# A change to a kernel

A Trainium2 kernel in raw Bass. Each change is traced through the code before it is run; then its result is given, and at the end why.

## The inputs

From the reference program:

~~~python
kernel_name = 'mk_decoder_postln_d4_seqx_r8_a9c818'
~~~

The reference program's inputs, by name, type and shape:

~~~text
x: float32 [16, 64, 128]
ctx_1024: float32 [16, 64, 128]
mask_BxSx1_ff1: float32 [16, 64, 1]
mask_BxS2_bk0: bool [16, 64]
mask_SxS2_bk1: bool [64, 64]
mask_Bx1xSxS2_ik1: int32 [16, 1, 64, 64]
L0_attn_Wq_w: float32 [128, 128]
L0_attn_Wq_b: float32 [128]
L0_attn_Wk_w: float32 [128, 128]
L0_attn_Wk_b: float32 [128]
L0_attn_Wv_w: float32 [128, 128]
L0_attn_Wv_b: float32 [128]
L0_attn_Wo_w: float32 [128, 128]
L0_attn_Wo_b: float32 [128]
L0_attn_Ww_w: float32 [16, 128]
L0_attn_Ww_b: float32 [16]
L0_attn_Wr_w: float32 [16, 128]
L0_attn_Wr_b: float32 [16]
L0_xattn_WQ: float32 [128, 128]
L0_xattn_bQ: float32 [128]
L0_xattn_WK: float32 [128, 128]
L0_xattn_bK: float32 [128]
L0_xattn_WV: float32 [128, 128]
L0_xattn_bV: float32 [128]
L0_xattn_WO: float32 [128, 128]
L0_xattn_bO: float32 [128]
L0_ffn_wqkv: float32 [2, 128, 1536]
L0_ffn_q_scale: float32 [2, 64]
L0_ffn_k_scale: float32 [2, 64]
L0_ffn_wo: float32 [2, 512, 128]
L0_ffn_ln_g: float32 [2, 128]
L0_ffn_ln_b: float32 [2, 128]
L0_ffn_w1: float32 [2, 128, 682]
L0_ffn_b1: float32 [2, 682]
L0_ffn_w2: float32 [2, 341, 128]
L0_ffn_b2: float32 [2, 128]
L1_attn_W_qkv: float32 [384, 128]
L1_xattn_Wq: float32 [128, 128]
L1_xattn_bq: float32 [128]
L1_xattn_Wk: float32 [128, 128]
L1_xattn_bk: float32 [128]
L1_xattn_Wv: float32 [128, 128]
L1_xattn_bv: float32 [128]
L1_xattn_Wo: float32 [128, 128]
L1_xattn_bo: float32 [128]
L1_ffn_scores: float32 [512, 8]
L1_ffn_expert_weights: float32 [512, 2]
L1_ffn_top_experts: int32 [512, 2]
L1_ffn_w1: float32 [128, 1024]
L1_ffn_w2: float32 [1024, 128]
L2_attn_W_in: float32 [128, 128]
L2_attn_b_in: float32 [128]
L2_attn_W_out: float32 [128, 128]
L2_attn_b_out: float32 [128]
L2_attn_decay: float32 []
L2_attn_mix: float32 []
L2_xattn_Wqkv: float32 [128, 384]
L2_xattn_bqkv: float32 [384]
L2_xattn_Wo: float32 [128, 128]
L2_xattn_bo: float32 [128]
L2_ffn_w_router: float32 [16, 128]
L2_ffn_gate_up_proj: float32 [16, 128, 512]
L2_ffn_down_proj: float32 [16, 256, 128]
L2_ffn_w_gate: float32 [256, 128]
L2_ffn_w_up: float32 [256, 128]
L2_ffn_w_down: float32 [128, 256]
L3_attn_W_q: float32 [128, 128]
L3_attn_W_k: float32 [128, 128]
L3_attn_W_v: float32 [128, 128]
L3_attn_W_o: float32 [128, 128]
L3_attn_b_o: float32 [128]
L3_attn_rel_emb: float32 [511, 8]
L3_xattn_Wq: float32 [128, 128]
L3_xattn_Wk: float32 [128, 128]
L3_xattn_Wv: float32 [128, 128]
L3_xattn_Wo: float32 [128, 128]
L3_ffn_Wg: float32 [8, 128]
L3_ffn_W1: float32 [8, 128, 512]
L3_ffn_b1: float32 [8, 512]
L3_ffn_W2: float32 [8, 512, 128]
L3_ffn_b2: float32 [8, 128]
~~~

## The kernel

This version passes the check below. Parts that the changes do not touch are left out, as marked.

~~~python
from contextlib import ExitStack
import numpy as np
import concourse.bass as bass
from concourse import mybir
ALU = mybir.AluOpType
ACT = mybir.ActivationFunctionType
F32 = mybir.dt.float32
I32 = mybir.dt.int32
U8 = mybir.dt.uint8
BF16 = mybir.dt.bfloat16
AX = mybir.AxisListType
P = 128
B, S = 16, 64
TOK = B * S
HALF = TOK // 2
NB = HALF // S
NT = HALF // P
MT = 2 * NT
MB = 2 * NB
# ... lines 20 to 24 left out
NE3, NF3 = 8, 512
ATT = ["x0", "a1", "x1", "x2", "a3", "x3"]
FIRST = [("Aw", 416), ("Ab", 416), ("ident", 128), ("blocks", 128), ("seq_of", 8), ("neghalf", 1)]
REST = [("Ao", 128), ("Abo", 128), ("par16", 2), ("par32", 2), ("pair16", 8), ("pair32", 16),
        ("causal", 64), ("down16", 16), ("down8", 8), ("cosq", 64), ("sinq", 64),
# ... lines 30 to 33 left out
for _l in range(2):
    REST += [(f"f{_l}.b1a", 3), (f"f{_l}.b1g", 3), (f"f{_l}.b2", 1), (f"f{_l}.g", 1), (f"f{_l}.b", 1),
# ... lines 36 to 42 stand in the diff
    EARLY += [(f"f{_l}.wqkv", 1536), (f"f{_l}.wo", 512), (f"f{_l}.w1", 2 * HID), (f"f{_l}.w2", 384)]
EARLY += [("g.w1", 1024), ("g.w2", 1024)]
# ... lines 45 to 60 left out
        for lag, step in enumerate(steps):
# ... lines 62 to 64 left out
LOCAL_BANK = {"q": (6,), "k": (1,), "tq": (5,), "tk": (4,), "sc": (3,), "v": (3,), "tp": (7,), "va": (0, 2), "out":
# ... lines 66 to 108 left out
def local_plan():
    rows, queue = {}, {}
# ... lines 111 to 120 left out
    for _ in rows:
        found = {}
        for step, ns in queue.items():
# ... lines 124 to 140 left out
        rank, start, n, step = min(picks, key=lambda p: p[1])
        engine, name = step.split(".")
        us, _, freed = rows[n, step]
# ... lines 144 to 147 left out
            for b in LOCAL_BANK[name]:
                held[b] = freed
# ... lines 150 to 156 stand in the diff
CHAIN_BANK = {"k": 4, "v": 7, "q": 4, "tu0": 3, "tu1": 3, "va0": 6, "va1": 7, "fo": 5, "y": 2, "x": 5, "in": 7, "up0":
              5, "up1": 2, "dn": 4, "lg": 0, "rk": 6}
CHAIN_RANK = {"pe.sc": 2.5, "pe.v": 9.5, "pe.tu": -5.0, "pe.rel": -11.0, "dve.mix": 6.0, "act.ex": 11.5, "pe.va": 3.0,
              "pe.y": -2.5, "pe.x": -0.5, "dve.re": 5.5, "pool.xb": 19.5, "dve.on": 0.5, "act.k": -9.0, "act.o": -8.0,
              "dve.v": -10.5, "pe.up": -13.0, "pool.ce": -1.0, "act.pt": -4.0, "pe.fo": -3.5, "act.up": 4.5,
              "act.rel": -2.0, "pe.in": -12.0, "act.in": 9.5, "pool.kv": -1.0, "act.q": -8.0, "act.x": -2.0,
              "act.out": -7.5, "pe.dn": -3.0, "dve.scan": -6.5, "pe.q": -1.5, "pe.k": -2.0, "dve.fi": -9.5, "pool.rs":
              2.0, "dve.sc": -6.5, "pe.lg": -2.5, "dve.e1": 1.5, "pe.rk": 5.0, "dve.e2": 14.0, "dve.sl": 10.5,
# ... lines 165 to 183 left out
def chain_rows(name, t, s_):
    rows = []
    if name in ATT:
        src = [] if name[0] == "x" else ["x"]
        if name == "x3":
            rows += [("pool.kv", 0, []), ("pe.q", 0, ["x"]), ("act.q", 0, ["pe.q"])]
        else:
            rows += [("pe.k", 0, src), ("act.k", 0, ["pe.k"]), ("pool.kv", 0, ["act.k"])]
# ... lines 192 to 198 stand in the diff
            if name not in ("a1", "x1"):
                rows.append(("pool.ce", h, ["dve.sc"]))
            rows += [("act.ex", h, ["dve.sc" if name in ("a1", "x1") else "pool.ce"]), ("pe.tu", h, ["act.ex"]),
                     ("act.pt", h, ["pe.tu"])]
        rows += [("pe.va", 0, ["act.pt", "dve.v"]), ("dve.on", 0, ["pe.va"])]
        if name == "x2" and s_ == 0:
            return rows
        rows += [("pe.fo", 0, ["dve.on"]), ("act.o", 0, ["pe.fo"]), ("pe.y", 0, ["act.o"])]
    elif name == "ema":
        rows += [("dve.mix", 0, ["x"]), ("pe.in", 0, ["dve.mix"]), ("act.in", 0, ["pe.in"]), ("dve.scan", 0, ["act.in"]),
                 ("pe.y", 0, ["dve.scan"])]
    elif name != "gelu" or t < NT:
        rows.append(("pe.y", 0, ["g"] if name == "gelu" else []))
    if name in BIASED:
        rows.append(("pool.xb", 0, ["normed"]))
    return rows + [("dve.re", 0, ["pe.y"] * (name != "gelu" or t < NT) + ["pool.xb"] * (name in BIASED) + ["x"] * (name == "gelu")),
                   ("pool.rs", 0, ["dve.re"]), ("dve.fi", 0, ["pool.rs"]), ("pe.x", 0, ["dve.fi"]), ("act.x", 0, ["pe.x"])]
# ... lines 216 to 222 stand in the diff
def tile_order(stages):
    own = [(k, name, t) for k, name in enumerate(stages) if name != "g" for t in range(MT)]
# ... lines 225 to 292 left out
    for _ in jobs:
# ... lines 294 to 341 left out
WIDE3 = 2 * NF3 + 4
# ... lines 343 to 347 left out
def decoder(nc, small, early, xperm, xtok, ctxT, mrow, mcol, mtok, pad_rows, att_rows, ik_rows, exw,
# ... lines 349 to 351 left out
    n_first = sum(n for _, n in FIRST)
    RAWS, VS_WIDE, VS_NARROW = 3, 6, 4
    slots_x = nc.dram_tensor("slots_x", (BLOCKS * P, P + 1), F32, kind="Internal").ap()
    back_y = nc.dram_tensor("back_y", (TOK + BLOCKS * P, P), F32, kind="Internal").ap()
# ... lines 356 to 362 stand in the diff
        def sem(name):
            return ctx.enter_context(nc.semaphore(name))
        loaded = width - len(ATT) * P
        W = sb("W", [P, loaded])
        big = sb("big", [P, 12288])
# ... lines 368 to 373 left out
        HT = sb("HT", [P, MB, S])
        CT = sb("CT", [P, TOK])
        Q = sb("Q", [P, VS_WIDE, 2, P])
        VX = sb("VX", [P, VS_WIDE, 16, 9])
        VX32 = sb("VX32", [P, VS_NARROW, 32, 5])
# ... lines 379 to 384 left out
        OB = sb("OB", [P, 4, P])
        WO = sb("WO", [P, len(ATT), P])
        oT = sb("oT", [P, 2, P])
# ... lines 388 to 393 stand in the diff
        mixed = sb("mixed", [P, 3, P])
        x2b = sb("x2b", [P, 2])
# ... lines 396 to 400 left out
        BV = sb("BV", [P, 3, P])
# ... lines 402 to 417 left out
        zero = sb("zero", [P, P])
# ... lines 419 to 438 left out
        def w(name, a=0, b=None):
            o, n = at[name]
            return W[:, o + a:o + (n if b is None else b)]
# ... lines 442 to 457 left out
        before = PM[:, :, :, :].rearrange("p a b q -> p (a b q)")[:, 0:(BLOCKS + 1) * NE2].rearrange("p (j e) -> p j e", e=NE2)
# ... lines 459 to 470 left out
        def room(a, n, pattern, **k):
            return big[:, a:a + n].rearrange(pattern, **k)
# ... lines 473 to 479 left out
        SS = room(2112, 64, "p (j n) -> p j n", j=2)
        SG = room(2176, 64, "p (j n) -> p j n", j=2)
        QK = room(2304, 512, "p (j n) -> p j n", j=2)
        VW = room(2816, 256, "p (j n) -> p j n", j=2)
        VJ = room(3072, 1024, "p (j s n) -> p j s n", j=2, s=4)
        AM = room(5120, 1024, "p (j s n) -> p j s n", j=2, s=8)
        QTp = room(7168, 256, "p (j n) -> p j n", j=2)
        first_w = [cap[:, i].rearrange("p b k -> p (b k)")[:, 0:WIDE2] for i in range(2)] + [
# ... lines 488 to 493 stand in the diff
                    Q[:, :, :, :].rearrange("p a c q -> p (a c q)")[:, 0:2 * NF3]]
        XK = [VX32[:, :, :, :].rearrange("p a h d -> p (a h d)")[:, 0:EARLY3 * (P + 1)].rearrange("p (t n) -> p t n", t=EARLY3),
              HT[:, :, :].rearrange("p b k -> p (b k)")[:, 0:EARLY3 * (P + 1)].rearrange("p (t n) -> p t n", t=EARLY3)]
# ... lines 497 to 506 left out
        first_in, rest_in, masks_in, f0_in, f1_in, g_in, e2_in, e3_in, wo_in = (sem(n) for n in (
# ... lines 508 to 511 left out
        dve_link, act_link, pool_link = sem("dve_link"), sem("act_link"), sem("pool_link")
        pool_init, init_dve, mixed_ready, mixed_full, quad_ready, masked = (sem(n) for n in (
# ... lines 514 to 517 left out
        z_ready, ss0_ready, vw_ready, am_ready, vj_ready = (sem(n) for n in (
            "z_ready", "ss0_ready", "vw_ready", "am_ready", "vj_ready"))
        q_full, v_full, k_full, scored, turned, valued, folded, y_full, x_turned, inner_full, rel_full = (sem(n) for n in (
            "q_full", "v_full", "k_full", "scored", "turned", "valued", "folded", "y_full", "x_turned", "inner_full", "rel_full"))
        q_split, k_copied, k_split, exped, pt_ready, o_ready, xt_ready, ht_ready, inner_ready, rel_ready = (sem(n) for n in (
# ... lines 523 to 552 left out
        xg_in = [sem(f"xg_in{i}") for i in range(2)]
        xg3_in = [(xg_in[0], 16), (xg_in[1], 16 * (len(BATCHES) - 1)), (f0_in, 16), (f1_in, 16), (g_in, 16), (token_in, 16)]
# ... lines 555 to 560 stand in the diff
            "x1": dict(i=2, heads=16, scale=8 ** -0.5, mask=None, ctx=True),
            "x2": dict(i=3, heads=32, scale=4 ** -0.5, mask=1, ctx=True),
            "a3": dict(i=4, heads=16, scale=8 ** -0.5, mask="rel", ctx=False),
# ... lines 564 to 570 left out
        def tile(ap, t):
            return ap[:, t * P:(t + 1) * P]
# ... lines 573 to 588 left out
        def q_slot(name, t):
            return heads_at[name, t] % VS_WIDE
        def values_of(name, t):
            if name == "x2":
                return VX32[:, t % VS_NARROW], 5
            if name == "x3":
                return (values3[:, t] if t < MT - 1 else vx7[:, :, :]), 9
            return VX[:, wide_at[name, t] % VS_WIDE], 9
        def bc(ap, shape, dim):
            return ap.unsqueeze(dim).to_broadcast(shape)
        def numbers(row, n, top, engine):
            return list(nc.values_load_multi_w_load_instructions(row[0:1, 0:n], engines=[engine], min_val=0, max_val=top,
# ... lines 601 to 606 stand in the diff
        def whole(work):
            for _ in work:
                pass
        def woven(engine, chain, first_ffn):
            layers, after = first_ffn(), chain(1)
            for step, name, t, h in chain(0):
                if name == "x0":
                    for _ in range(LOCAL_HEAD[engine].get((step, t), 0)):
# ... lines 615 to 622 left out
        def _(sp):
            sp.dma_start(W[:, 0:n_first], small[:, 0:n_first]).then_inc(first_in, 16)
            sp.dma_start(XP, xperm).then_inc(first_in, 16)
            sp.dma_start(W[:, n_first:], small[:, n_first:loaded]).then_inc(rest_in, 16)
            for b in range(2):
                r = slice(b * S, (b + 1) * S)
                for dst, rows_ in ((cap[:, 0, 0:MT], mrow), (m_pad, pad_rows), (m_ik, ik_rows)):
                    sp.dma_start(dst[r], rows_.rearrange("p (t b) k -> p t b k", b=2)[r, :, b, :]).then_inc(masks_in, 16)
# ... lines 631 to 645 left out
            a1, a2 = eat["f1.wqkv"][0], eat["g.w1"][0]
            sp.wait_ge(ot_stored, 8)
# ... lines 648 to 656 stand in the diff
                         allow_slow_non_contiguous=True).then_inc(e3_in, 16)
            sp.dma_start(slots_x[:, P:P + 1].rearrange("(i p) n -> p i n", p=P), token_of[:, :].unsqueeze(2),
                         allow_slow_non_contiguous=True).then_inc(e2_in, 16)
# ... lines 660 to 664 left out
            def slots_in(slots, blocks):
                for i, (a, b) in enumerate(BATCHES):
                    rows = pr[:, :, :, :, :].rearrange("p z i b k -> p (z i) (b k)")
                    home = rows[:, a:b, :] if b <= 16 else sm[:, 0:2, :].rearrange("p z (i n) -> p (z i) n", n=P)[:, a - 16:b - 16, :]
                    sp.dma_start(home, slots[a * P:b * P, 0:P].rearrange("(i p) n -> p i n", p=P)).then_inc(xg_in[min(i, 1)], 16)
                sp.dma_start(token_of[:, 0:blocks].unsqueeze(2), slots[:, P:P + 1].rearrange("(i p) n -> p i n", p=P),
                             allow_slow_non_contiguous=True).then_inc(token_in, 16)
            sp.wait_ge(scattered, 16 * MT)
            slots_in(slots_x, BLOCKS)
            sp.wait_ge(y_stored, 16 * BLOCKS)
# ... lines 675 to 692 stand in the diff
                sp.dma_start(e3_w[:, e:e + 4, 0:NF3], e3w1[e:e + 4].rearrange("e p n -> p e n")).then_inc(e3_in, 16)
                for c in range(4):
# ... lines 695 to 723 left out
        def _(pe):
            due = Tally()
            hold = {}
            def fill(b, used_by):
                if b in hold:
                    pe.wait_ge(*hold[b])
                hold[b] = (used_by, due(used_by))
                return bank[b]
# ... lines 732 to 734 left out
            for step, g in lagged(MIX0, 8):
# ... lines 736 to 739 left out
                if step == "state":
                    pe.wait_ge(vw_ready, due(vw_ready))
                    pe.transpose(fill(2, qT_ready)[:, 0:P], QK[:, j, 0:P], ident).then_inc(qT_full, 1)
                    pe.wait_ge(vj_ready, due(vj_ready))
# ... lines 744 to 751 left out
                if step == "mix":
# ... lines 753 to 760 left out
                    if g == 1:
                        pe.wait_ge(mixed_ready, 1)
# ... lines 763 to 790 left out
            def chain(part):
                at_ = {}
# ... lines 793 to 796 left out
                for step, name, u, t, s_, h in planned[part]["pe"]:
# ... lines 798 to 801 left out
                    if a:
# ... lines 803 to 805 left out
                        own_q = Q[:, q_slot(name, t), :, :]
# ... lines 807 to 810 left out
                    if step == "in":
                        pe.wait_ge(inp_ready, due(inp_ready))
                        mm(fill(BK["in"], inner_ready)[:, 0:P], w("ema.in"), tile(YF, t), start=True, stop=True).then_inc(inner_full, 1)
                    if step == "y" and not a:
# ... lines 815 to 829 left out
                        elif name == "ema":
                            pe.wait_ge(ema_ready, due(ema_ready))
                            mm(ps[:, 0:P], tile(G[:, 1, :], t % 4), w("ema.out"), start=True, stop=True).then_inc(y_full, 1)
                        else:
                            pe.transpose(ps[:, 0:P], tile(YF, t), ident).then_inc(y_full, 1)
                    if step in ("k", "v"):
                        if a["ctx"]:
                            pe.wait_ge(masks_in, MASKS_IN)
                        else:
                            pe.wait_ge(xt_ready, at_["x", t])
                    if step == "k":
                        mm(fill(BK["k"], k_copied)[:, 0:P], w(f"{name}.k") if wide else mixed[:, 2, :], tile(src, t), start=True,
                           stop=True).then_inc(k_full, 1)
                        at_["k", u] = due(k_split)
                    if step == "v":
                        values(fill(BK["v"], v_split), tile(src, t), w(f"{name}.v"), wide).then_inc(v_full, 1)
                        at_["v", t] = due.now(v_split)
                    if step == "q":
                        pe.wait_ge(xt_ready, at_["x", t])
                        mm(fill(BK["q"], q_split)[:, 0:P], w(f"{name}.q") if wide else mixed[:, 1, :], tile(XT, t), start=True,
# ... lines 850 to 859 stand in the diff
                        freed = {None: centered, "rel": rel_added}.get(a["mask"], capped)
                        ps = [fill(r, freed) for r in range(2)]
                        for c in range(2):
                            for b in range(2):
                                for r in range(2):
                                    rows, m = slice(r * S, (r + 1) * S), slice(b * S, (b + 1) * S)
# ... lines 866 to 877 left out
                    if step == "va":
                        pe.wait_ge(pt_ready, at_["p", u])
                        pe.wait_ge(v_split, at_["v", t])
# ... lines 881 to 890 left out
                    if step == "fo":
                        pe.wait_ge(on_ready, at_["on", t])
                        pe.transpose(fill(BK["fo"], o_ready)[:, 0:P], OB[:, heads_at[name, t] % 4, :], ident).then_inc(folded, 1)
                        at_["o", t] = due.now(o_ready)
                    if step == "y" and a:
                        pe.wait_ge(o_ready, at_["o", t])
# ... lines 897 to 1047 left out
            def top1_ffn():
                logits("e2.r", NE2, range(MT - 1, MT))
                def shared_up(hh, c, part):
                    b = (2 if part else 4) + c
                    mm(fill(b, mid_ready if part else silu_ready)[:, :], w("e2.u" if part else "e2.g", c * P, (c + 1) * P),
                       half(XT, hh), start=True, stop=True).then_inc(up_mid if part else gate_mid, 1)
# ... lines 1054 to 1142 left out
            pe.wait_ge(pool_init, 4)
# ... lines 1144 to 1149 left out
        def _(act):
# ... lines 1151 to 1172 left out
            def shifted_out(t, b):
# ... lines 1174 to 1176 left out
                act.copy(HT[S:P, 2 * t:2 * t + 2, 1:S], src[S:P, :, 0:S - 1]).then_inc(ht_ready, 1)
            def chain(part):
                for step, name, u, t, s_, h in planned[part]["act"]:
# ... lines 1180 to 1186 left out
                    if step == "in":
                        act.wait_ge(inner_full, due(inner_full))
                        act.activation(tile(G[:, 0, :], t % 4), bank[BK["in"]][:, 0:P], ACT.Relu, bias=w("ema.bin")).then_inc(inner_ready, 1)
# ... lines 1190 to 1193 left out
                    if step == "q":
# ... lines 1195 to 1198 left out
                        last.then_inc(q_split, 1)
                    if step == "rel":
                        for b in (2 * t, 2 * t + 1):
                            act.wait_ge(rel_full, b + 1)
                            if b >= 4:
                                act.wait_ge(rel_stored[b % 2], 16 * ((b - 4) // 2 + 1))
                            act.copy(G[:, b % 4, :], bank[6 + b % 2][:, :]).then_inc(rel_ready, 1)
# ... lines 1206 to 1210 left out
                    if step == "pt":
                        act.wait_ge(turned, due(turned))
                        act.copy(pT[:, u % 2, 4 * h:4 * h + 4, :],
                                 bank[BK[f"tu{h}"]][:, :].rearrange("p (h n) -> p h n", h=4)).then_inc(pt_ready, 1)
# ... lines 1215 to 1230 left out
            def first_ffn():
                act.wait_ge(zeroed, 1)
                exps = False
                for step, l, t, n in local["act"]:
# ... lines 1235 to 1296 left out
                    if step == "dn":
                        act.wait_ge(down_full, n + 1)
                        act.activation(tile(YF, t), bank[LOCAL_BANK["dn"][0]][:, 0:P], ACT.Identity,
                                       bias=w(f"f{l}.b2")).then_inc(yf_ready, 1)
# ... lines 1301 to 1306 left out
            def top1_ffn():
# ... lines 1308 to 1311 left out
                def fetch(j):
                    if j >= 4:
                        act.wait_ge(block_full, j - 3)
                    act.copy(first_w[j % 4], big[:, bass.ds(start[j], WIDE2)]).then_inc(first_staged, 1)
# ... lines 1316 to 1380 left out
        def _(dve):
            due = Tally()
            def link(ins):
                ins.then_inc(dve_link, 1)
                dve.wait_ge(dve_link, due(dve_link))
            tt, ts, stt = dve.tensor_tensor, dve.tensor_scalar, dve.scalar_tensor_tensor
            def turned_weights():
                dve.wait_ge(rest_in, 16)
# ... lines 1389 to 1391 left out
                last.then_inc(mixed_ready, 1)
# ... lines 1393 to 1398 left out
            def value_bias():
                dve.wait_ge(rest_in, 16)
                for i, name in enumerate(BIASED_V):
                    wide = att[name]["heads"] == 16
                    rows_ = w(f"{name}.bv").rearrange("p (r e n) -> p r e n", r=2 if wide else 4, e=2)
                    for e in range(2):
                        own = slice(e * S, (e + 1) * S)
                        dst = BV[own, i, :].rearrange("p (b r n) -> p b r n", b=2, r=2 if wide else 4)
                        for b in range(2):
                            last = dve.tensor_copy(dst[:, b], rows_[own, :, e, :])
                link(last)
            def rel_rows():
                for e in range(2):
# ... lines 1412 to 1418 stand in the diff
                link(dve.memset(next_token[:, S:S + 1], 0.0))
            def fading():
                link(dve.memset(fade[:, :, :], 1.0))
                link(dve.memset(fade[:, :, 0:1], 0.0))
                link(ts(fade[:, :, :], fade[:, :, :], w("decay"), None, ALU.mult))
                ts(omix[:, :], w("mix"), -1.0, 1.0, ALU.mult, ALU.add).then_inc(init_dve, 1)
            def mask_x0():
# ... lines 1426 to 1430 left out
                ts(c0, c0, BIG, None, ALU.add).then_inc(masked, 1)
            def mask_x2():
# ... lines 1433 to 1435 left out
                ts(c1, c1, -1e9 / att["x2"]["scale"], None, ALU.add).then_inc(masked, 1)
            def mask_x3():
                link(ts(cap3, m_ik[:, :, :], 0.0, BIG, ALU.not_equal, ALU.mult))
                ts(cap3, cap3, -1e9 / att["x3"]["scale"], None, ALU.add).then_inc(masked, 1)
# ... lines 1440 to 1467 left out
            for step, g in lagged(MIX0, 8):
                j = g % 2
                if step == "project":
# ... lines 1471 to 1478 left out
                    ts(SS[:, j, :], SS[:, j, :], 1e-24, None, ALU.max).then_inc(ss0_ready, 1)
                if step == "scale":
                    dve.wait_ge(rn0_ready, g + 1)
                    if g >= 2:
                        dve.wait_ge(vj_ready, g - 1)
# ... lines 1484 to 1490 left out
                    tt(VW[:, j, :].rearrange("p (h d) -> p h d", d=8),
                       Z[:, j, 256:384].rearrange("p (h d) -> p h d", d=8),
                       bc(SG[:, j, 0:16], [P, 16, 8], 2), ALU.mult).then_inc(vw_ready, 1)
                if step == "state":
                    if g >= 2:
                        dve.wait_ge(mix_full, g - 1)
                    for h in range(2):
                        dve.wait_ge(state_full, 2 * g + h + 1)
                        tt(AM[:, j, 4 * h:4 * h + 4, :], bank[STATE_BANK[j][h]][:, 0:4 * S].rearrange("p (s n) -> p s n", s=4),
                           bc(w("blocks", 0, S), [P, 4, S], 1), ALU.mult).then_inc(am_ready, 1)
# ... lines 1501 to 1508 left out
            def finish(src, t, first=0, r=None):
                i = first + (t if r is None else r) % 4
                ts(X[:, t, :], src, mv[:, i, 0:1], rstd[:, i, :], ALU.subtract, ALU.mult).then_inc(x_ready, 1)
# ... lines 1512 to 1515 left out
            def chain(part):
                used = {}
                xt_at = {}
                for step, name, u, t, s_, h in planned[part]["dve"]:
# ... lines 1520 to 1525 left out
                    if step == "mix":
# ... lines 1527 to 1530 left out
                        stt(y[:, :, 1:S], x[:, :, 0:S - 1], omix[:, :], y[:, :, 1:S], ALU.mult, ALU.add).then_inc(inp_ready, 1)
# ... lines 1532 to 1535 left out
                    if step == "v":
# ... lines 1537 to 1542 left out
                        if name in BIASED_V:
                            tt(V[:, :, 0:d], v, BV[:, BIASED_V.index(name), :].rearrange("p (h d) -> p h d", d=d), ALU.add).then_inc(v_split, 1)
                        else:
                            dve.tensor_copy(V[:, :, 0:d], v).then_inc(v_split, 1)
                    if step == "sc":
# ... lines 1548 to 1551 left out
                        for b in (h,):
# ... lines 1553 to 1555 left out
                            sc = bank[b][:, :].rearrange("p (h k) -> p h k", h=8)
                            dst = sm[:, slot, :].rearrange("p (h k) -> p h k", h=8)
                            top = mx[:, slot, :]
                            if a["mask"] is None:
                                link(dve.tensor_reduce(top, sc, AX.X, ALU.max))
                                tt(dst, sc, bc(top, [P, 8, S], 2), ALU.subtract).then_inc(centered, 1)
                                continue
                            if a["mask"] == "rel":
                                for c in range(2):
                                    dve.wait_ge(rel_back[(2 * t + c) % 4], 32 * ((2 * t + c) // 4 + 1))
                                tt(sm[:, slot, :].rearrange("p (b n) -> p b n", b=2),
# ... lines 1567 to 1573 stand in the diff
                            dve.tensor_reduce(top, dst, AX.X, ALU.max).then_inc(mx_ready, 1)
                    if step == "on":
                        lo, hi = BK["va0"], BK["va1"]
                        o = bass.AP(tensor=bank[lo].tensor, offset=bank[lo].offset,
# ... lines 1578 to 1580 left out
                        dst = OB[:, heads_at[name, t] % 4, :].rearrange("p (s e h d) -> p s e h d", e=2, h=8, d=d)[:, s_]
                        tt(dst, o[:, :, :, 0:d], bc(rs[:, u % 2, :, :], [P, 2, 8, d], 3), ALU.mult).then_inc(on_ready, 1)
                    if step == "re":
# ... lines 1584 to 1593 left out
                        if name == "x0":
                            stt(out_, bank[BK["y"]][:, 0:P], m_tok[:, t:t + 1], XB[:, t, :], ALU.mult, ALU.add).then_inc(y_used, 1)
                        elif name == "gelu":
                            dve.wait_ge(ew_ready, 1)
                            stt(out_, bank[BK["y"]][:, 0:P], ew[:, t:t + 1], X[:, t, :], ALU.mult, ALU.add).then_inc(y_used, 1)
# ... lines 1599 to 1619 left out
            def early_first():
# ... lines 1621 to 1624 left out
                stt(l8, one8, -BIG, l8, ALU.mult, ALU.add).then_inc(lg_ready, 1)
# ... lines 1626 to 1640 left out
            def first_ffn():
# ... lines 1642 to 1651 left out
                for step, l, t, n in local["dve"]:
# ... lines 1653 to 1657 left out
                    if step == "r1":
# ... lines 1659 to 1661 left out
                        ts(ss[:, t, :], ss[:, t, :], 1e-24, None, ALU.max).then_inc(ss_ready, 1)
# ... lines 1663 to 1676 left out
                    if step == "mx":
# ... lines 1678 to 1680 left out
                        sc = bank[LOCAL_BANK["sc"][0]][:, :].rearrange("p (h k) -> p h k", h=8)
                        own = sm[:, t % 2, :].rearrange("p (h k) -> p h k", h=8)
                        tt(own, sc, bc(w("causal"), [P, 8, S], 1), ALU.min).then_inc(f_capped, 1)
# ... lines 1684 to 1734 left out
            def top1_ffn():
# ... lines 1736 to 1759 left out
                ts(slot[:, :], col[:, 3, :], -1.0, None, ALU.add).then_inc(slot_ready, 1)
# ... lines 1761 to 1763 left out
                ts(owner[:, :], whose[:, :], float(NE2 - 1), float(WIDE2), ALU.min, ALU.mult).then_inc(slot_ready, 1)
# ... lines 1765 to 1781 left out
                for i in range(BLOCKS + 4):
                    for lag, work in ((4, result), (2, hidden), (0, copied)):
                        if 0 <= i - lag < BLOCKS:
# ... lines 1785 to 1791 stand in the diff
                dve.tensor_copy(values3[:, NT:MT - 1, :, 0:8], four(bank[6][:, 0:(NT - 1) * P], NT - 1))
                dve.tensor_copy(vx7[:, :, 0:8], bank[6][:, (NT - 1) * P:].rearrange("p (h d) -> p h d", d=8)).then_inc(v_split, 1)
            def top2_ffn():
                late = slice(EARLY3, MT)
                l8, one8, two8 = lg[:, late, 0:NE3], hot[:, late, 0, :], hot[:, late, 1, :]
                ts(XK[1][:, :, P].bitcast(I32), XB_id[:, late, P].bitcast(I32), float(TOK + SPARE3), None, ALU.add).then_inc(init_dve, 1)
# ... lines 1798 to 1819 left out
                ts(pad3[:, :], padf[:, :], 1.0, float(P + 1), ALU.add, ALU.mult).then_inc(slot_ready, 1)
# ... lines 1821 to 1835 left out
                ts(first3[:, :], firstf, float(P + 1), None, ALU.mult).then_inc(slot_ready, 1)
# ... lines 1837 to 1846 left out
                def fetch(j):
# ... lines 1848 to 1850 left out
                    dve.tensor_copy(staged_w[j % 3], big[:, bass.ds(start[j], 2 * NF3)]).then_inc(staged, 1)
# ... lines 1852 to 1867 left out
                def add_rows(hh, k):
                    dve.wait_ge(rel_back[2 * hh + k], 32 * MB // 4 + 16)
# ... lines 1870 to 1875 left out
                for hh in range(2):
# ... lines 1877 to 1883 left out
                    ts(rstd[:, own, :], mv[:, own, 1:2], EPS, None, ALU.add).then_inc(var_ready, 1)
                    dve.wait_ge(score_ready, 3 + hh)
                    stt(veps[:, own, :], mv[:, own, 0:1], -1.0, rstd[:, own, :], ALU.mult, ALU.mult).then_inc(rstd_ready, 1)
                    for t in range(NT * hh, NT * hh + NT, 2):
# ... lines 1888 to 1894 stand in the diff
            ts(XK[0][:, :, P].bitcast(I32), XB_id[:, 0:EARLY3, P].bitcast(I32), float(TOK + SPARE3), None, ALU.add)
            whole(chain(2))
            top2_ffn()
        @block.gpsimd
        def _(pool):
            due = Tally()
            def link(ins):
                ins.then_inc(pool_link, 1)
                pool.wait_ge(pool_link, due(pool_link))
# ... lines 1904 to 1910 stand in the diff
            pool.wait_ge(first_in, 32)
            link(tt(half_of[:, :], w("seq_of", 0, 4), w("seq_of", 4, 8), ALU.add))
            for step, g in lagged(MIX0, 8):
                j = g % 2
                if step == "scale":
# ... lines 1916 to 1918 left out
                    tt(VJ[:, j, :, :], bc(VW[:, j, :], [P, 4, P], 1), bc(half_of[:, :], [P, 4, P], 2),
                       ALU.mult).then_inc(vj_ready, 1)
            pool.wait_ge(rest_in, 16)
# ... lines 1922 to 1930 left out
            def chain(part):
                normed = [name for name in CHAINS[part] if name != "g"]
                first = (0, 3 * MT, 8 * MT)[part]
                for step, name, u, t, s_, h in planned[part]["pool"]:
                    if step == "xb":
# ... lines 1936 to 1940 left out
                        if name == "x0":
                            link(ts(XB[:, t, :], w("x0.bo"), m_tok[:, t:t + 1], None, ALU.mult))
                            tt(XB[:, t, :], X[:, t, :], XB[:, t, :], ALU.add).then_inc(xb_ready, 1)
                        else:
# ... lines 1945 to 1950 stand in the diff
                            pool.wait_ge(scored, 2 * MT * 5 + 2 * (t + 5))
                        else:
                            pool.wait_ge(k_copied, due(k_copied))
                        quad = quad16[:, :] if name != "x2" else quad32[:, 4 * s_:4 * s_ + 4]
                        tt(keys(u), bc(KS[:, u % 4, :] if name != "x3" else tile(keys3, t), [P, 4, P], 1), bc(quad, [P, 4, P], 2), ALU.mult).then_inc(k_split, 1)
                    if step == "ce":
# ... lines 1957 to 1959 left out
                        tt(v, v, bc(mx[:, slot, :], [P, 8, S], 2), ALU.subtract).then_inc(pcentered, 1)
# ... lines 1961 to 1969 left out
            def sent(a, b):
                for m in range(a, b):
                    t = m // 2
                    row = XK[t // EARLY3][:, t % EARLY3, :] if m % 2 else XB_id[:, t, :]
                    pool.wait_ge(xs_ready, MT + m + 1)
                    pool.indirect_dma_start(slots3_x, bass.IndirectOffsetOnAxis(ap=slot3[:, m:m + 1], axis=0), row, None).then_inc(scattered, 16)
            def first_ffn():
                var_before = 2 * MT
                for step, l, t, n in local["pool"]:
# ... lines 1979 to 1984 left out
                    if step == "zq":
# ... lines 1986 to 1988 left out
                        tt(zq, zq, bc(rn[:, t, 0:8], [P, 8, S], 2), ALU.mult).then_inc(zr_ready, 1)
                    if step == "zk":
# ... lines 1991 to 1993 left out
                        tt(zk, zk, bc(rn[:, t, 8:16], [P, 8, S], 2), ALU.mult).then_inc(zk_ready, 1)
                    if step == "ce":
                        pool.wait_ge(f_mx, n + 1)
                        v = sm[:, t % 2, :].rearrange("p (h k) -> p h k", h=8)
                        tt(v, v, bc(mx[:, t % 2, :], [P, 8, S], 2), ALU.subtract).then_inc(f_centered, 1)
                    if step == "pn":
                        pool.wait_ge(sum_ready, n + 1)
                        v = PR(t).rearrange("p (g k) -> p g k", g=8)
                        tt(v, v, bc(mx[:, 2 + t % 2, :], [P, 8, S], 2), ALU.mult).then_inc(pn_ready, 1)
# ... lines 2003 to 2011 left out
                tt(ew[:, :].unsqueeze(2), ew2[:, :, 0:1], ew2[:, :, 1:2], ALU.add).then_inc(ew_ready, 1)
# ... lines 2013 to 2029 left out
            pool.memset(vx7[:, :, 8:9], 1.0).then_inc(pool_init, 1)
# ... lines 2031 to 2074 left out
def rows(v):
# ... lines 2076 to 2078 left out
def kernel(**inputs):
# ... lines 2080 to 2088 left out
    qkv1, qkv2, b2 = i["L1_attn_W_qkv"].T, i["L2_xattn_Wqkv"], i["L2_xattn_bqkv"]
# ... lines 2090 to 2102 left out
    fill = np.zeros(3 * P - HID, np.float32)
    for l in range(2):
        b1 = i["L0_ffn_b1"][l]
        w2 = cat([i["L0_ffn_w2"][l], np.zeros((3 * P - HID, P), np.float32)], 0)
        parts.update({
            f"f{l}.b1a": cat([b1[:HID], fill]).reshape(3, P).T, f"f{l}.b1g": cat([b1[HID:], fill]).reshape(3, P).T,
            f"f{l}.b2": i["L0_ffn_b2"][l][:, None], f"f{l}.g": i["L0_ffn_ln_g"][l][:, None],
            f"f{l}.b": i["L0_ffn_ln_b"][l][:, None],
            f"f{l}.qs": rows(i["L0_ffn_q_scale"][l]), f"f{l}.ks": rows(i["L0_ffn_k_scale"][l]),
# ... lines 2112 to 2117 stand in the diff
        "ema.bout": rows(i["L2_attn_b_out"]), "decay": rows(i["L2_attn_decay"]), "mix": rows(i["L2_attn_mix"]),
# ... lines 2119 to 2125 stand in the diff
    two = lambda v: cat([v, v], 0)
    exw = np.zeros((P, 2 * NT, 2), np.float32)
    ew = i["L1_ffn_expert_weights"]
    exw[:, 0:ew.shape[0] // P] = ew.reshape(-1, P, 2).transpose(1, 0, 2)
    arrays = {
        "small": pack(FIRST + REST, parts), "early": pack(EARLY, parts),
        "xperm": x.transpose(2, 1, 0).reshape(P, TOK),
# ... lines 2133 to 2146 left out
        args.append(nc.dram_tensor(n, a.shape, mybir.dt.from_np(a.dtype), kind="ExternalInput").ap())
# ... lines 2148 to 2151 left out
~~~

## The check

Each version is built for the chip and then run in the instruction-level simulator with its race detector on. The run must end, and the outputs must be finite and agree with the reference within bounds. A version can fail by a data race, a semaphore race, a deadlock, NaN or inf, wrong values, a read of memory that it has not written, or a refusal by the build. The simulator fills memory that was never written with NaN and refuses most reads of bytes that still belong to an earlier tile. The race detector takes semaphore waits and drains, with what follows from them, as order. Queue order serves between TensorE's matmuls and transposes, except in the row-tile case below; on another engine it does not order a compute instruction's write after an earlier compute instruction's read, whatever the distance. It also counts as data races, when nothing orders them, two engines on one PSUM bank and 32-partition quadrant, reads included; two matmuls from different row tiles of one tiling mode into one bank and quadrant; and two Pool instructions in which different Q7 cores both read or both write the same 16 partitions, the cores being counted from each operand's start partition. A wait on an engine's compute instruction covers its earlier compute instructions. Most reads of SBUF or PSUM bytes last written under another tensor's name are refused, padding included.

## Change 1, to the kernel above

~~~diff
--- before.py
+++ after.py
@@ -36,7 +36,7 @@
              (f"f{_l}.qs", 64), (f"f{_l}.ks", 64), (f"f{_l}.qsr", 64), (f"f{_l}.ksr", 64)]
 REST += [("ema.in", 128), ("ema.out", 128), ("ema.bin", 1), ("ema.bout", 128),
          ("decay", 1), ("mix", 1), ("e2.r", 16), ("e2.g", 256), ("e2.u", 256), ("e2.d", 256),
-         ("e3.r", 8), ("e3.b1", 32), ("e3.b2", 128), ("rel", 64)]
+         ("e3.r", 8), ("e3.b1", 32), ("e3.b2", 128), ("rel", 64), ("spot", 2 * 64), ("ahead", 64)]
 REST += [(f"{_a}.o", 128) for _a in ATT]
 EARLY = []
 for _l in range(2):
@@ -150,7 +150,7 @@
         out[engine].append((name, n // MT, n % MT, n))
     return out, max(end.values())
 CHAIN_US = {"pe.k": 0.36, "act.k": 0.3, "pool.kv": 1.05, "pe.v": 0.36, "dve.v": 0.4, "pe.q": 0.36, "act.q": 0.92, "pe.rel": 1.0, "act.rel": 1.3,
-            "dma.rel": 6.0, "pe.sc": 0.95, "dve.sc": 1.4, "pool.ce": 1.05, "act.ex": 0.65, "pe.tu": 0.5, "act.pt": 0.6,
+            "dma.rel": 6.0, "pool.rq": 0.6, "pe.sc": 0.95, "dve.sc": 1.4, "pool.ce": 1.05, "act.ex": 0.65, "pe.tu": 0.5, "act.pt": 0.6,
             "pe.va": 0.95, "dve.on": 0.5, "pe.fo": 0.2, "act.o": 0.3, "pe.y": 0.25, "dve.re": 0.95, "pool.rs": 0.9,
             "dve.fi": 0.2, "pe.x": 0.25, "act.x": 0.3, "pool.xb": 0.4, "dve.mix": 0.75, "pe.in": 0.36, "act.in": 0.4,
             "dve.scan": 0.45, "pe.lg": 0.45, "act.lg": 0.25, "dve.e1": 1.6, "dve.e2": 1.8, "pe.rk": 0.6, "dve.sl": 0.9, "pe.up": 0.65, "act.up": 0.65, "pe.dn": 0.65, "act.out": 0.65}
@@ -192,7 +192,7 @@
             if s_ == 0:
                 rows += [("pe.v", 0, src), ("dve.v", 0, ["pe.v"]), ("pe.q", 0, ["x"]), ("act.q", 0, ["pe.q"])]
         if name == "a3":
-            rows += [("pe.rel", 0, ["act.q"]), ("act.rel", 0, ["pe.rel"]), ("dma.rel", 0, ["act.rel"])]
+            rows += [("pool.rq", 0, ["act.q"]), ("pe.rel", 0, ["pool.rq"]), ("act.rel", 0, ["pe.rel"]), ("dma.rel", 0, ["act.rel"])]
         rows.append(("pe.sc", 0, ["pool.kv", "act.q"]))
         for h in range(2):
             rows.append(("dve.sc", h, ["pe.sc"] + ["dma.rel"] * (name == "a3")))
@@ -216,7 +216,7 @@
 CHAIN_RINGS = [
     ("pe.k", "pe.sc", 4, 4), ("pool.kv", "pe.sc", 4, 4), ("dve.sc", "act.ex", 4, 4), ("act.ex", "act.pt", 4, 4), ("pe.tu", "pe.va", 2, 2), ("pe.q", "pe.sc", 6, 6),
     ("pe.v", "pe.va", 6, 4), ("pe.va", "pe.fo", 4, 2), ("pe.fo", "pe.y", 2, 2), ("dve.re", "dve.fi", 4, 4),
-    ("dve.mix", "dve.scan", 4, 4), ("pe.in", "ema.y", 4, 4), ("act.rel", "dma.rel", 2, 2), ("dma.rel", "a3.sc", 2, 2)]
+    ("dve.mix", "dve.scan", 4, 4), ("pe.in", "ema.y", 4, 4), ("act.rel", "dma.rel", 2, 2), ("dma.rel", "a3.sc", 2, 2), ("pool.rq", "pe.rel", 2, 2)]
 def place(name, t):
     at = MIDDLE_AT[name]
     return at[0] if name == "g" else at[t // NT] + (2 if name == "x2" else 1) * (t % NT)
@@ -356,7 +356,7 @@
     slots3_flat = nc.dram_tensor("slots3_x", (ROWS3 * (P + 1),), F32, kind="Internal").ap()
     slots3_x = slots3_flat.rearrange("(r n) -> r n", n=P + 1)
     back3_y = nc.dram_tensor("back3_y", (2 * TOK + SPARE3, P), F32, kind="Internal").ap()
-    scratch = nc.dram_tensor("rel_scratch", (MB, P * 512), F32, kind="Internal")
+    scratch = nc.dram_tensor("rel_scratch", (MB, P * 513), F32, kind="Internal")
     with ExitStack() as ctx:
         def sb(name, shape, dt=F32):
             return ctx.enter_context(nc.sbuf_tensor(name, shape, dt))
@@ -388,6 +388,7 @@
         cap = sb("cap", [P, 2, MB, S])
         KS = sb("KS", [P, 4, P])
         relp = sb("relp", [P, 8, S])
+        beyond = sb("beyond", [P, MB])
         bqm = sb("bqm", [P, 6, 2])
         quad16 = sb("quad16", [P, 4])
         quad32 = sb("quad32", [P, 8])
@@ -488,6 +489,9 @@
             Q[:, :, :, :].rearrange("p a c q -> p (a c q)")[:, i * WIDE2:(i + 1) * WIDE2] for i in range(2)]
         e2_w = room(0, NE2 * WIDE2, "p (e n) -> p e n", e=NE2)
         e3_w = room(0, NE3 * WIDE3, "p (e n) -> p e n", e=NE3)
+        relc = room(NE3 * WIDE3, 2 * 512, "p (c h k) -> p c h k", c=2, h=8)
+        RQ = room(NE3 * WIDE3 + 2 * 512, 2 * 256, "p (j c b s) -> p j c b s", j=2, c=2, b=2)
+        early_keys = room(NE3 * WIDE3 + 3 * 512, 2 * S, "p (c k) -> p c k", c=2)
         keys3 = cap[:, 0].rearrange("p b k -> p (b k)")
         values3 = cap[:, 1].rearrange("p b k -> p (b k)")[:, 0:(MT - 1) * 144].rearrange("p (t h d) -> p t h d", h=16, d=9)
         staged_w = [cap[:, 0].rearrange("p b k -> p (b k)"), cap[:, 1].rearrange("p b k -> p (b k)"),
@@ -555,6 +559,7 @@
         b2_full, h3_full, staged = (sem(n) for n in ("b2_full", "h3_full", "staged"))
         h3_ready = sem("h3_ready")
         acc_ready, row_added = (sem(n) for n in ("acc_ready", "row_added"))
+        beyond_in, relc_ready, rq_ready = rest_in, mixed_ready, vj_ready
         att = {
             "x0": dict(i=0, heads=16, scale=P ** -0.5, mask=0, ctx=True),
             "a1": dict(i=1, heads=16, scale=8 ** -0.5, mask=None, ctx=False),
@@ -601,6 +606,9 @@
                                                                  skip_runtime_bounds_check_because="held in range where it is formed")[1])
         local = local_plan()[0]
         planned = [chain_plan(stages)[0] for stages in CHAINS]
+        def q_count(name, t):
+            queries = [(n, i) for part in planned for s, n, _, i, _, _ in part["act"] if s == "q"]
+            return queries.index((name, t)) + 1
         def order_in(engine, step, n):
             both = [(s, i) for s, _, _, i in local[engine] if s in (("st", "fr") if engine == "dve" else ("st", "fs"))]
             return both.index((step, n)) + 1
@@ -648,9 +656,12 @@
             sp.dma_start(big[:, 0:a1], early[:, 0:a1]).then_inc(f0_in, 16)
             sp.dma_start(big[:, a1:a2], early[:, a1:a2]).then_inc(f1_in, 16)
             sp.dma_start(big[:, a2:ewidth], early[:, a2:ewidth]).then_inc(g_in, 16)
-            sp.wait_ge(pool_init, 4)
+            sp.wait_ge(pool_init, 5)
             sp.dma_start(slots_x[:, 0:P].rearrange("(i p) n -> p i n", p=P), bc(zero[:, :], [P, BLOCKS, P], 1)).then_inc(e2_in, 16)
             sp.dma_start(slots3_x[NE3 * REGION3:, 0:P].rearrange("(i p) n -> p i n", p=P), bc(zero[:, :], [P, BLOCKS3, P], 1)).then_inc(e3_in, 16)
+            sp.wait_ge(rest_in, 16)
+            sp.dma_start(scratch.ap().rearrange("m (p n) -> p m n", n=513)[:, :, 512:513], beyond[:, :].unsqueeze(2),
+                         allow_slow_non_contiguous=True).then_inc(beyond_in, 16)
             sp.wait_ge(gelu_done, 1)
             sp.wait_ge(x_ready, 5 * MT + 1)
             sp.dma_start(slots3_x[NE3 * REGION3:, P:P + 1].rearrange("(i p) n -> p i n", p=P), token_of[:, 0:BLOCKS3].unsqueeze(2),
@@ -675,18 +686,19 @@
             for hh in range(2):
                 sp.dma_start(X1[:, NT * hh:NT * hh + NT, :],
                              back_y[HALF * hh:HALF * (hh + 1), :].rearrange("(t p) n -> p t n", p=P)).then_inc(gathered, 16)
+            sp.wait_ge(beyond_in, 32)
             for t in range(MT):
                 for b in (2 * t, 2 * t + 1):
                     sp.wait_ge(rel_ready, b + 1)
-                    sp.dma_start(scratch.ap()[b].rearrange("(p n) -> p n", n=512),
+                    sp.dma_start(scratch.ap()[b].rearrange("(p n) -> p n", n=513)[:, 0:512],
                                  G[:, b % 4, :]).then_inc(rel_stored[b % 2], 16)
                 for b in (2 * t, 2 * t + 1):
                     sp.wait_ge(rel_stored[b % 2], 16 * (t + 1))
                     if b >= 4:
                         sp.wait_ge(rel_added, 2 * (t - 1))
                     for c in range(2):
-                        skew = bass.AP(tensor=scratch, offset=b * P * 512 + c * S * 512 + S - 1,
-                                       ap=[[511, S], [1, 512]])
+                        skew = bass.AP(tensor=scratch, offset=b * P * 513 + c * S * 513 + S - 1,
+                                       ap=[[512, S], [1, 512]])
                         sp.dma_start(RB[b % 4][c * S:(c + 1) * S, :], skew).then_inc(rel_back[b % 4], 16)
             sp.wait_ge(block_full, BLOCKS)
             for e in range(0, NE3, 4):
@@ -850,10 +862,11 @@
                            stop=True).then_inc(q_full, 1)
                         at_["q", t] = due.now(q_split)
                     if step == "rel":
-                        pe.wait_ge(q_split, at_["q", t])
+                        pe.wait_ge(rq_ready, 8 + t + 1)
+                        pe.wait_ge(relc_ready, 2)
                         for c in range(2):
-                            mm(fill(6 + c, rel_ready)[:, :], own_q[:, c, :],
-                               relp[:, :, :].rearrange("p h k -> p (h k)"), start=True, stop=True).then_inc(rel_full, 1)
+                            mm(fill(6 + c, rel_ready)[:, :], RQ[:, t % 2, c, :, :].rearrange("p b s -> p (b s)"),
+                               relc[:, c, :, :].rearrange("p h k -> p (h k)"), start=True, stop=True).then_inc(rel_full, 1)
                     if step == "sc":
                         pe.wait_ge(q_split, at_["q", t])
                         pe.wait_ge(k_split, at_["k3", t] if name == "x3" else at_["k", u])
@@ -1412,7 +1425,13 @@
                     pair = w("pair16").rearrange("p (r e i) -> p e r i", r=2, e=2)[:, e]
                     last = tt(relp[:, :, :].rearrange("p (r i e) k -> p e r i k", r=2, e=2)[:, e],
                               w("rel").unsqueeze(1).unsqueeze(1).to_broadcast([P, 2, 2, S]), bc(pair, [P, 2, 2, S], 3), ALU.mult)
-                return last
+                for c in range(2):
+                    ts(early_keys[:, c, :], w("ahead"), w("par16", 1 - c, 2 - c), None, ALU.mult)
+                link(last)
+                for c in range(2):
+                    last = stt(relc[:, c, :, :], relp[:, :, :], w("par16", c, c + 1), bc(early_keys[:, c, :], [P, 8, S], 1),
+                               ALU.mult, ALU.add)
+                last.then_inc(relc_ready, 1)
             def token_shift():
                 dve.tensor_copy(next_token[:, 1:P], w("ident", 0, P - 1))
                 link(dve.memset(next_token[:, 0:1], 0.0))
@@ -1567,7 +1586,6 @@
                                    bank[b][:, :].rearrange("p (b n) -> p b n", b=2),
                                    RBs[t % 2][:, :, b * 256:(b + 1) * 256], ALU.add).then_inc(rel_added, 1)
                                 dve.wait_ge(rel_added, due(rel_added))
-                                link(tt(dst, dst, bc(w("causal"), [P, 8, S], 1), ALU.min))
                             else:
                                 tt(dst, sc, bc(CAPS[a["mask"]][:, t, :], [P, 8, S], 1), ALU.min).then_inc(capped, 1)
                                 dve.wait_ge(capped, due(capped))
@@ -1785,7 +1803,7 @@
                             work(i - lag)
             def context3():
                 four = lambda v, n: v.rearrange("p (t h d) -> p t h d", t=n, d=8)
-                dve.wait_ge(pool_init, 5)
+                dve.wait_ge(pool_init, 6)
                 dve.wait_ge(v_full, due(v_full))
                 dve.tensor_copy(values3[:, 0:NT, :, 0:8], four(bank[2][:, :], NT)).then_inc(v_split, 1)
                 dve.wait_ge(v_full, due(v_full))
@@ -1888,7 +1906,7 @@
                         ts(X[:, t, :], total_y[:, t, :], mv[:, t, 0:1], rstd[:, t, :], ALU.subtract, ALU.mult).then_inc(x_ready, 1)
             woven("dve", chain, first_ffn)
             top1_ffn()
-            link(rel_rows())
+            rel_rows()
             mask_x3()
             context3()
             dve.memset(newrow[:, 1:NE2:2, 0:1], 1.0).then_inc(init_dve, 1)
@@ -1904,7 +1922,7 @@
             tt, ts = pool.tensor_tensor, pool.tensor_scalar
             power = w("neghalf")
             n_init = 0
-            for v, number in ((VX[:, :, :, 8:9], 1.0), (VX32[:, :, :, 4:5], 1.0), (HT[:, :, 0:1], 0.0), (zero[:, :], 0.0)):
+            for v, number in ((VX[:, :, :, 8:9], 1.0), (VX32[:, :, :, 4:5], 1.0), (HT[:, :, 0:1], 0.0), (zero[:, :], 0.0), (beyond[:, :], -1e30)):
                 pool.memset(v, number).then_inc(pool_init, 1)
             pool.memset(QM[:, :, :, :, :], 0.0)
             pool.memset(ON[:, :, :, :], 0.0).then_inc(zeroed, 1)
@@ -1945,6 +1963,12 @@
                             b = w("Abo") if name == "a0" else w("ema.bout") if name == "ema" else X1[:, t, :] if name == "top1" else w(
                                 f"{name}.bo")
                             tt(XB[:, t, :], X[:, t, :], b, ALU.add).then_inc(xb_ready if name in ATT else xtail_ready, 1)
+                    if step == "rq":
+                        if t >= 2:
+                            pool.wait_ge(rel_full, 2 * (t - 1))
+                        pool.wait_ge(q_split, q_count(name, t))
+                        tt(RQ[:, t % 2, :, :, :], Q[:, q_slot(name, t), :, :].rearrange("p c (b s) -> p c b s", b=2),
+                           bc(w("spot").rearrange("p (c s) -> p c s", c=2), [P, 2, 2, S], 2), ALU.add).then_inc(rq_ready, 1)
                     if step == "kv":
                         if name == "x3":
                             pool.wait_ge(k_copied, due.now(k_copied))
@@ -2112,6 +2136,10 @@
             f"f{l}.qsr": rows(i["L0_ffn_q_scale"][l][swap]), f"f{l}.ksr": rows(i["L0_ffn_k_scale"][l][swap]),
             f"f{l}.wqkv": i["L0_ffn_wqkv"][l], f"f{l}.wo": chunks(i["L0_ffn_wo"][l]), f"f{l}.w1": i["L0_ffn_w1"][l],
             f"f{l}.w2": chunks(w2)})
+    p_ = np.arange(P)
+    row = p_ // 16 * 8 + p_ % 8
+    spot = (row[:, None] == np.arange(S)[None, :])[:, None, :] & (p_[:, None] // 8 % 2 != np.arange(2)[None, :])[:, :, None]
+    ahead = np.where(np.arange(S)[None, :] < S - 1 - row[:, None], -1e30, 0.0)
     parts.update({
         "g.w1": i["L1_ffn_w1"], "g.w2": chunks(i["L1_ffn_w2"]),
         "ema.in": i["L2_attn_W_in"].T, "ema.out": i["L2_attn_W_out"].T, "ema.bin": i["L2_attn_b_in"][:, None],
@@ -2119,7 +2147,7 @@
         "e2.r": i["L2_ffn_w_router"].T, "e2.g": i["L2_ffn_w_gate"].T, "e2.u": i["L2_ffn_w_up"].T,
         "e2.d": chunks(i["L2_ffn_w_down"].T), "e3.r": i["L3_ffn_Wg"].T,
         "e3.b1": i["L3_ffn_b1"].reshape(NE3 * 4, P).T, "e3.b2": i["L3_ffn_b2"],
-        "rel": np.tile(i["L3_attn_rel_emb"][0:S].T, (16, 1)),
+        "rel": np.tile(i["L3_attn_rel_emb"][0:S].T, (16, 1)), "spot": spot.reshape(P, 2 * S), "ahead": ahead,
     })
     x = i["x"]
     mask = i["mask_BxSx1_ff1"].reshape(B, S)
~~~

### Trace

1. The diff in order.
 - Packing: `REST` gains `spot` (128 columns) and `ahead` (64).
 - Plan tables: `pool.rq` at 0.6 us, a row between `act.q` and `pe.rel`, and a ring of 2.
 - DRAM: `rel_scratch` rows go from 512 to 513 elements.
 - SBUF: new `beyond` [P, MB]; new views `relc`, `RQ`, `early_keys` in `big` past `NE3 * WIDE3`.
 - Semaphores: `beyond_in`, `relc_ready`, `rq_ready` alias `rest_in`, `mixed_ready`, `vj_ready`. `q_count` is a new helper.
 - SP: `pool_init` 5, a DMA of `beyond` into column 512, a wait for 32, new strides.
 - PE `rel`: `RQ` and `relc` into banks 6 and 7.
 - DVE: `rel_rows` extended and its outer `link` removed; the causal `min` removed; `pool_init` 6 in `context3`.
 - Pool: a fifth memset, and step `rq`.
 - Host: `spot` and `ahead` tables.

2. Skew arithmetic. Row s of sequence c starts at `c*S*513 + 63 + 512*s` = `(c*S+s)*513 + 63 - s`. For s=0 it covers columns 63..512 and then 0..61 of the next row. For s=30 it starts at 33, takes 33..512, then 0..31 of row 31. For s=63 it takes 0..511 exactly, so nothing leaves the tensor. Element (h,k) sits at column `64h + 63 - s + k`; with k<=s it stays inside head h.

3. Does every k>s land on a masked value? Its index in the following head is k-s-1, in 0..62-s. `ahead` holds -1e30 for columns below 63-row, which includes 62-s. For head 7 the first such element is column 512, from `beyond`, and the rest are columns 0..61-s of row s+1, masked below 62-s. The map holds, so the mask is complete.

4. Does the matmul deliver that mask once? `row = p//16*8 + p%8` takes each value 0..63 once per parity of p//8. `spot` is 1 only on the parity other than c, where the split query for c should be zero. `relc[:, c]` carries `relp` on parity c and `ahead` on the other. Each output gets exactly one `ahead` term beside the old product. The score plus -1e30 is finite, and k=s stays unmasked. The lines that form `Q` are left out; the split by parity is implied by the old use with all eight `relp` columns.

5. Space in `big`. `NE3*WIDE3` = 8*1028 = 8224. `relc` is 8224..9247, `RQ` 9248..9759, `early_keys` 9760..9887, all below 12288. The e3 loads stay below 8224. The e2 weights may cover the tail, but `rel_rows()` follows DVE's `top1_ffn()`, whose last `result` must follow the last block's matmuls and hence its staging; that chain runs partly through omitted lines.

6. Now `rel_rows` itself. The issue order on DVE is:
 - `last = tt(relp[...e=0])`, `last = tt(relp[...e=1])`
 - `ts(early_keys[:, 0, :], w("ahead"), ...)`, `ts(early_keys[:, 1, :], ...)`
 - `link(last)`
 - `stt(relc[:, 0], relp, ..., bc(early_keys[:, 0, :]...))`, `stt(relc[:, 1], ...)`.
 Which instruction does `link(last)` wait for? `link(ins)` does `ins.then_inc(dve_link, 1)` and then `dve.wait_ge(dve_link, due(dve_link))`. `last` is still the e=1 `tt`, because neither `ts` is assigned to it. The increment therefore belongs to the second `tt`, which precedes both `ts` in the queue.

7. Does that wait cover `early_keys`? A wait on a compute instruction covers its engine's earlier compute instructions: both `tt` writes of `relp` are covered. The two `ts` are later than the signalling instruction, so they are not. After the wait passes, `stt` for c=0 reads `early_keys[:, 0, :]` with only one DVE instruction between it and its writer, and `stt` for c=1 reads `early_keys[:, 1, :]` two instructions after its writer. No semaphore and no drain instruction stands between. The Trainium skill's Vector engine page says the pipeline DRAIN does not make a same-engine read after write safe and that a semaphore is the ordering. It also measured that one intervening DVE op removed staleness on hardware, but the detector counts waits and drains as order, not distance. The file's own `fading` links each dependent memset and `ts`.

8. Could another wait close it? No wait other than the one inside `link(last)` is printed between the `ts` lines and the `stt` lines. The final `last.then_inc(relc_ready, 1)` comes after the read. The pair is therefore unordered on every schedule.

9. Remaining waits. `pool_init`: five memsets give 5, `vx7` gives 6, and SP's 5 and `context3`'s 6 match; PE's 4 is weaker yet still met. `beyond_in`: SP waits `rest_in` 16 before it adds the second 16, so earlier waits for 16 keep their meaning. `mixed_ready` goes 1 then 2, both from DVE in order. `vj_ready` ends MIX0 at 8; `rq` t=0 makes it 9, t=3 makes it 12, t=7 makes it 16, equal to `8 + t + 1`.

10. `RQ` reuse: slot t%2 for t=2 waits `rel_full` 2, i.e. both matmuls of tile 0; for t=7 it waits 12, tiles 0..5. The Pool `rq` waits `q_split` at the plan's count before reading `Q`. PE's `rel` waits for `rq_ready`, so an overwrite of the `Q` slot that follows that `rel` follows Pool's read. The removed `link(tt(... min))` leaves `dst` guarded by the `rel_added` wait just before the reduce. These close.

11. Weighing. The arithmetic, the counters and the buffer placement hold as far as printed. The `early_keys` read in `rel_rows` is not covered by `link(last)`, on every schedule, and it comes before any a3 value is formed. The forecast is a data race reported between the `ts` writes and the `stt` reads of `early_keys` on the Vector engine.

Verdict before the run: it fails with a data race (chance of passing: 6 in 100).

### Result

The version failed with a data race.

~~~text
RaceCondition: Single-core race (core 0)
READ(big) without proper synchronization with prior op WRITE(big) which is DVE instruction #1083, but this READ is only synchronized with DVE instructions through #1082.
Prior Instruction I-12450 : DVE TensorScalarPtr out=[dt.float32@big_set+9760:[[12288, 128], [1, 64]]] in=[dt.float32@W_set+7638:[[7702, 128], [1, 64]], dt.float32@W_set+1354:[[7702, 128], [1, 1]]] op0=AluOpType.mult reverse0=False op1=AluOpType.bypass reverse1=False apply_transpose=False is_tensor_scalar_addr=False is_scalar_tensor_tensor=False is_tensor_tensor_scan=False negate_second_output=False 
Current Instruction I-12453 : DVE TensorScalarPtr wait:S[dve_link]>=274 out=[dt.float32@big_set+8224:[[12288, 128], [1, 512]]] in=[dt.float32@relp_set:[[512, 128], [1, 512]], dt.float32@W_set+1353:[[7702, 128], [1, 1]], dt.float32@big_set+9760:[[12288, 128], [0, 8], [1, 64]]] op0=AluOpType.mult reverse0=False op1=AluOpType.add reverse1=False apply_transpose=False is_tensor_scalar_addr=False is_scalar_tensor_tensor=True is_tensor_tensor_scan=False negate_second_output=False 
~~~

## Trying a fix

Step 7 of the trace found it: the read at `big_set+8224` is the first `stt`, and its wait `S[dve_link]>=274` reaches DVE instruction #1082. The write of `early_keys` at `big_set+9760` is #1083, outside `link(last)`.

~~~diff
--- before.py
+++ after.py
@@ -1427,5 +1427,5 @@
                               w("rel").unsqueeze(1).unsqueeze(1).to_broadcast([P, 2, 2, S]), bc(pair, [P, 2, 2, S], 3), ALU.mult)
                 for c in range(2):
-                    ts(early_keys[:, c, :], w("ahead"), w("par16", 1 - c, 2 - c), None, ALU.mult)
+                    last = ts(early_keys[:, c, :], w("ahead"), w("par16", 1 - c, 2 - c), None, ALU.mult)
                 link(last)
                 for c in range(2):
~~~

With `last` naming the second `ts`, `link(last)` waits for both writes of `early_keys` and for the earlier `tt` writes of `relp`, so both `stt` reads are covered. No increment is added and no space is taken. The remaining risk is a fault hidden behind this early stop: the shared semaphores, the reuse of `big`, or the order of the new Pool step against left-out lines. The printed counts agree, so a pass is likelier than not. Chance of passing: 80 in 100.

The patched version passed the check.

The pass confirms that moving the increment to the second `ts` orders both `early_keys` writes before both `stt` reads, and that no other fault stops this check; it was not run on a chip. One address given before the run needs correcting: `big_set+8224` is where the first `stt` writes `relc`, and the read that the message reports is its input at `big_set+9760`. The patch cures the fault and keeps the whole change. It gives up only the freedom of the `stt` for c=0 to start before the `ts` for c=1 ends. Wrapping that second `ts` in its own `link` would also do.

## Why change 1 failed

The rule is the check's: a wait covers the compute instruction that carries the increment and the earlier compute instructions on its engine, never later ones. Before the change `link(rel_rows())` put the increment on the last write of `relp`, and nothing read `early_keys`.

On a chip, the VectorE page of the Trainium skill measured stale same-engine reads only without a semaphore between consecutive ops, and found that one intervening DVE op removes them. Each `stt` here has one DVE op between it and its `early_keys` writer, so probably only the checker objects. These exact operands are not run on a chip, and the page says the compiler wants a semaphore for such a read.

The trace in hindsight. The forecast was right. Steps 6 and 7 decided it, and both hold; step 8 rightly found no other wait between the writes and the reads. The c=1 pair is exposed in the same way, though the run stopped at the c=0 pair. Step 4 rested on left-out lines for the parity split of `Q`, and step 5 for the end of `top1_ffn`. The patched version keeps the skew, the mask, the semaphore counts and the `RQ` reuse unchanged, so its pass settles those doubts for the check.

To carry over. When compute instructions are inserted between a producer and the `link(last)` that follows it, check which instruction `last` still names: the wait covers that one and the engine's earlier compute instructions, so new writers placed after it stay unordered with their readers unless another wait or a drain covers them.
